# Rebalancing of the DVE peak and rounding work and of the last ternary weight signs around the per-unit transform

A Trainium2 kernel in raw Bass, reviewed for correctness before it was run.

## The reference

~~~python
import numpy as np
import jax
import jax.numpy as jnp
def _softmax(x, axis=-1):
    return jax.nn.softmax(x, axis=axis)
def _gelu(x):
    return jax.nn.gelu(x, approximate=True)
def _silu(x):
    return jax.nn.silu(x)
def _sigmoid(x):
    return jax.nn.sigmoid(x)
def _layernorm(x, axis=-1, eps=1e-05):
    m = jnp.mean(x, axis=axis, keepdims=True)
    v = jnp.var(x, axis=axis, keepdims=True)
    return (x - m) / jnp.sqrt(v + eps)
def _scatter_add(tgt, idx, src, axis=0):
    return tgt.at[idx].add(src)
def _segment_sum(src, seg, n):
    return jax.ops.segment_sum(src, seg, n)
kernel_name = 'mk_flamingo_gated_d1_seqx_r4_b1c8b3'
def setup_inputs(seed: int=0):
    np.random.seed(seed)
    _w = jnp.asarray
    def _rec_inputs():
        import jax
        import jax.numpy as jnp
        _rk = jax.random.key(seed)
        x = 7.22e-05 + 1 * jax.random.normal(jax.random.fold_in(_rk, 1), (16, 128, 512), jnp.float32)
        _lenS = 128 - jax.random.randint(jax.random.fold_in(_rk, 7), (16,), 0, max(1, 128 // 4) + 1, jnp.int32)
        _lenS2 = 128 - jax.random.randint(jax.random.fold_in(_rk, 8), (16,), 0, max(1, 128 // 4) + 1, jnp.int32)
        _ctx_512P = jax.random.normal(jax.random.fold_in(_rk, 11), (16, 16, 128), jnp.float32)
        _ctx_512c = jax.random.dirichlet(jax.random.fold_in(_rk, 511), 0.3 * jnp.ones((16,), jnp.float32), (16, 128))
        _ctx_512t = jnp.einsum('bsk,bkd->bsd', _ctx_512c, _ctx_512P)
        _ctx_512t = _ctx_512t * jax.lax.rsqrt(jnp.mean(jnp.square(_ctx_512t)) + 1e-12) * 0.953939
        ctx_512 = -0.000514642 + 1.00011 * (_ctx_512t + 0.3 * jax.random.normal(jax.random.fold_in(_rk, 611), (16, 128, 128), jnp.float32))
        _g = jax.random.normal(jax.random.fold_in(_rk, 9001), (2, 1), jnp.float32)
        _g = jnp.sign(_g) * jnp.maximum(jnp.abs(_g), 1.0) + (_g == 0) * 1.0
        g_xattn = _g[0]
        g_ffn = _g[1]
        return (x, ctx_512, g_xattn, g_ffn)
    x, ctx_512, g_xattn, g_ffn = _rec_inputs()
    def _L0_xattn_setup():
        import jax, jax.numpy as jnp
        import numpy as np
        import math
        NUM_Q_HEADS = 32
        NUM_KV_HEADS = 8
        key = jax.random.key(seed)
        k1, k2, k3 = jax.random.split(key, 3)
        B, S, E = (2, 512, 512)
        kv_E = NUM_KV_HEADS * (E // NUM_Q_HEADS)
        q = jax.random.normal(k1, (B, S, E), dtype=jnp.float32)
        k = jax.random.normal(k2, (B, S, kv_E), dtype=jnp.float32)
        v = jax.random.normal(k3, (B, S, kv_E), dtype=jnp.float32)
        return {'q': q, 'k': k, 'v': v}
    _L0_xattn_all = _L0_xattn_setup()
    _L0_xattn_in = {k: v for k, v in _L0_xattn_all.items() if k in ()}
    del _L0_xattn_all
    def _L0_ffn_setup():
        import jax, jax.numpy as jnp
        import numpy as np
        EPS = 1e-05
        def fwht(x):
            orig_shape = x.shape
            n = orig_shape[-1]
            x = x.reshape(-1, n)
            h = 1
            while h < n:
                x = x.reshape(-1, n // (2 * h), 2, h)
                a, b = (x[:, :, 0, :], x[:, :, 1, :])
                x = jnp.stack([a + b, a - b], axis=2).reshape(-1, n)
                h *= 2
            return (x * (1.0 / np.sqrt(n))).reshape(orig_shape)
        def act_quant(x):
            scale = 127.0 / jnp.clip(jnp.max(jnp.abs(x), axis=-1, keepdims=True), EPS)
            q = jnp.clip(jnp.round(x * scale), -128.0, 127.0) / scale
            return x + jax.lax.stop_gradient(q - x)
        def weight_quant(w):
            scale = jnp.clip(jnp.mean(jnp.abs(w)), EPS)
            q = jnp.clip(jnp.round(w / scale), -1.0, 1.0) * scale
            return w + jax.lax.stop_gradient(q - w)
        def h_bitlinear(x, w):
            xq = act_quant(fwht(x))
            wq = weight_quant(w)
            return jnp.einsum('bsh,oh->bso', xq, wq)
        key = jax.random.key(seed)
        k1, k2, k3, k4 = jax.random.split(key, 4)
        H, I = (512, 2048)
        B, S = (2, 512)
        hidden_states = jax.random.normal(k1, (B, S, H), dtype=jnp.float32)
        w_gate = jax.random.normal(k2, (I, H), dtype=jnp.float32) * 0.02
        w_up = jax.random.normal(k3, (I, H), dtype=jnp.float32) * 0.02
        w_down = jax.random.normal(k4, (H, I), dtype=jnp.float32) * 0.02
        return {'hidden_states': hidden_states, 'w_gate': w_gate, 'w_up': w_up, 'w_down': w_down}
    _L0_ffn_all = _L0_ffn_setup()
    _L0_ffn_in = {k: v for k, v in _L0_ffn_all.items() if k in ('w_gate', 'w_up', 'w_down')}
    del _L0_ffn_all
    return {'x': x, 'ctx_512': ctx_512, 'g_xattn': g_xattn, 'g_ffn': g_ffn, 'L0_ffn_w_gate': _L0_ffn_in['w_gate'], 'L0_ffn_w_up': _L0_ffn_in['w_up'], 'L0_ffn_w_down': _L0_ffn_in['w_down']}
def reference(x, ctx_512, g_xattn, g_ffn, L0_ffn_w_gate, L0_ffn_w_up, L0_ffn_w_down):
    import jax
    import jax.numpy as jnp
    def _L0_xattn_ref(q, k, v):
        import jax, jax.numpy as jnp
        import numpy as np
        import math
        NUM_Q_HEADS = 32
        NUM_KV_HEADS = 8
        B, S, E = q.shape
        H, KV = (NUM_Q_HEADS, NUM_KV_HEADS)
        D = E // H
        G = H // KV
        scale = math.sqrt(D)
        qh = q.reshape(B, S, KV, G, D).transpose(0, 2, 3, 1, 4)
        kh = k.reshape(B, S, KV, D).transpose(0, 2, 1, 3)
        vh = v.reshape(B, S, KV, D).transpose(0, 2, 1, 3)
        scores = jnp.einsum('bkgsd,bktd->bkgst', qh, kh) / scale
        weights = jax.nn.softmax(scores, axis=-1)
        out = jnp.einsum('bkgst,bktd->bkgsd', weights, vh)
        return out.transpose(0, 3, 1, 2, 4).reshape(B, S, E)
    def _L0_ffn_ref(hidden_states, w_gate, w_up, w_down):
        import jax, jax.numpy as jnp
        import numpy as np
        EPS = 1e-05
        def fwht(x):
            orig_shape = x.shape
            n = orig_shape[-1]
            x = x.reshape(-1, n)
            h = 1
            while h < n:
                x = x.reshape(-1, n // (2 * h), 2, h)
                a, b = (x[:, :, 0, :], x[:, :, 1, :])
                x = jnp.stack([a + b, a - b], axis=2).reshape(-1, n)
                h *= 2
            return (x * (1.0 / np.sqrt(n))).reshape(orig_shape)
        def act_quant(x):
            scale = 127.0 / jnp.clip(jnp.max(jnp.abs(x), axis=-1, keepdims=True), EPS)
            q = jnp.clip(jnp.round(x * scale), -128.0, 127.0) / scale
            return x + jax.lax.stop_gradient(q - x)
        def weight_quant(w):
            scale = jnp.clip(jnp.mean(jnp.abs(w)), EPS)
            q = jnp.clip(jnp.round(w / scale), -1.0, 1.0) * scale
            return w + jax.lax.stop_gradient(q - w)
        def h_bitlinear(x, w):
            xq = act_quant(fwht(x))
            wq = weight_quant(w)
            return jnp.einsum('bsh,oh->bso', xq, wq)
        gate = h_bitlinear(hidden_states, w_gate)
        up = h_bitlinear(hidden_states, w_up)
        return h_bitlinear(jax.nn.silu(gate) * up, w_down)
    x = x + jnp.tanh(g_xattn[0]) * _L0_xattn_ref(_layernorm(x, axis=-1), ctx_512, ctx_512)
    x = x + jnp.tanh(g_ffn[0]) * _L0_ffn_ref(_layernorm(x, axis=-1), L0_ffn_w_gate, L0_ffn_w_up, L0_ffn_w_down)
    return x
_drawn_inputs = setup_inputs
def setup_inputs(seed=0):
    import zlib
    import numpy as np
    out = dict(_drawn_inputs(seed))
    spreads = {}
    factors = {}
    for name, (base, spread) in spreads.items():
        noise = np.random.default_rng([zlib.crc32(name.encode()), seed]).standard_normal(out[name].shape)
        drawn = base * np.exp(spread * noise) if base else spread * noise
        out[name] = jnp.asarray(drawn.astype(out[name].dtype))
    for name, factor in factors.items():
        out[name] = (out[name] * factor).astype(out[name].dtype)
    return out
~~~

## The kernel before

This version passed the check below.

Parts that the change does not touch are left out, as marked.

~~~python
from contextlib import ExitStack
import concourse.bass as bass
from concourse import mybir
F32 = mybir.dt.float32
F32R = mybir.dt.float32r
BF16 = mybir.dt.bfloat16
ALU = mybir.AluOpType
ACT = mybir.ActivationFunctionType
AX_X = mybir.AxisListType.X
P = 128
NB = 16
E = 512
NKV, G, D = 8, 4, 16
NH = NKV * G
HALF = NH // 2
ROWS = 2 * D
SLOT = 32
QUARTERS = 4
LEAD = 7
CHUNK = 4
I = 2048
NC = I // P
NJ = E // P
UB = 4
NU = NB // UB
UT = UB * P
T8 = P // NC
NG = UT // T8
NCH = 12
NGU = 8
GS = 3
CH = 2048
EPS = 1e-5
MAGIC = 12582912.0
C_E = float(E) ** -0.5
C_I = float(I) ** -0.5
QMAX = 127.0
# ... lines 38 to 46 left out
def reach(eng, sem, value):
    if not isinstance(value, int) or value > 0:
        eng.wait_ge(sem, value)
def reach_apart(eng, past, *pairs):
# ... lines 51 to 54 left out
def flamingo_block(nc, x, k_t, v, w, gates, ident, had, had16, g_mask, g_mask_t, t_mask, out):
    with ExitStack() as ctx:
        def sb(name, shape, dt):
            return ctx.enter_context(nc.sbuf_tensor(name, shape, dt))
        sems = {}
        def sem(name):
            if name not in sems:
                sems[name] = ctx.enter_context(nc.semaphore(name))
            return sems[name]
        ps = ctx.enter_context(nc.psum_tensor("ps", [P, 8, 512], F32))
        x_all = sb("x_all", [P, NB, E], F32)
        wst = sb("wst", [P, 25600], F32)
        with nc.sbuf_tensor("reg", [P, 16384], F32) as reg:
            pass
        y_split = nc.sbuf_tensor("y_split", [P, 8, 512], F32R)
        y_split = ctx.enter_context(y_split)
        reg_rest = sb("reg_rest", [P, 12288], F32)
        scratch4k = sb("scratch4k", [P, 1024], F32)
        tern = wst[:, 0:NCH * CH // 2].bitcast(BF16)
        tern_gu = tern[:, 0:8 * CH].rearrange("p (k m j o) -> p k m j o", k=NGU, m=2, j=NJ)
        tern_d = tern[:, 8 * CH:12 * CH].rearrange("p (c e) -> p c e", c=NC)
        DOWN_AT = (14336, 15360, 0, 2048, 1024, 4096, 5120, 6144)
        RAW_AT = (0, 1, 2, 3, 4, 5, 6, 11, 12, 13, 14, 15, 7, 8, 9, 10)
        def w_half(h):
            if h >= 2 * NGU:
                return reg[:, DOWN_AT[h - 2 * NGU]:DOWN_AT[h - 2 * NGU] + CH // 2]
            return wst[:, CH // 2 * RAW_AT[h] + 1024:CH // 2 * RAW_AT[h] + 1024 + CH // 2]
        def loaded(eng, h):
            if h < 2 * NGU:
                eng.wait_ge(sem(f"w_in{h // 2}"), 32)
            else:
# ... lines 86 to 110 left out
        X = wst[:, 12288:20480].rearrange("p (g c t) -> p g c t", g=NG, c=NC)
# ... lines 112 to 116 left out
        RING = 4
# ... lines 118 to 120 left out
        Z = reg_rest[:, 4096:12288].rearrange("p (g a) -> p g a", g=NG)
# ... lines 122 to 139 left out
        shift = sb("shift", [P, 2 + UB], F32)
        mhalf = sb("mhalf", [P, 1], F32)
        r_sum = sb("r_sum", [P, 2, HALF], F32)
        tg = sb("tg", [P, 2], F32)
        graw = sb("graw", [P, 2], F32)
        part = sb("part", [P, 2 * NCH], F32)
        wsum = sb("wsum", [P, 3], F32)
        wsc = sb("wsc", [P, 3], F32)
        magics = sb("magics", [P, 2], F32)
        m_magic, p_magic = magics[:, 0:1], magics[:, 1:2]
        w_inv = sb("w_inv", [P, 3], F32)
        wsd_tg = sb("wsd_tg", [P, 1], F32)
        f_max = sb("f_max", [P, 8], F32)
        diag = sb("diag", [P, P], F32)
        q_sc = diag[0:NG, :].rearrange("g (t c) -> g t c", c=NC)
        m8u = sb("m8u", [P, T8], F32)
        q_b = sb("q_b", [P, 512], BF16)
        su = sb("su", [NG, 2, T8], F32)
        mz = sb("mz", [P, NG], F32)
        cz = sb("cz", [NG, 6, T8], F32)
        sel_of = mz[:, 0:2]
        z_sc = sb("z_sc", [P, NG], F32)
        f_sel = sb("f_sel", [P, UB, T8], F32)
        f_toks = sb("f_toks", [P, 2, UB], F32)
        f_tok, f_tok_last = f_toks[:, 0, :], f_toks[:, 1, :]
        C_BANKS = 2
        M_BANK = ps[:, 6, 0:256].bitcast(BF16)
        def row_banks(r):
            return 2 * (r % 3) if r < LEAD else 0
        FIRST_TURN, FIRST_HAD, SECOND_TURN = (0, 3, 6, 9), (2, 5, 8, 11), (6, 9, 12, 15)
        INPUT_PEAK, INPUT_ROUND = {3: 0, 6: 1, 9: 2, 12: 3}, {4: 0, 7: 1, 10: 2, 13: 3}
        PEAKS = {5: 0, 8: 1, 11: 2}
        Y_BANKS, Z_BANKS = (4, 5, 3), (6, 7)
        LAST_DVE, LAST_ACT = (0, 2, 4, 6), (1, 3, 5, 7)
        AHEAD = 11
        KEPT_FILL = {14: (11, 16)}
        LAST_PEAKS = {5: 0, 7: 1, 9: 2, 11: 3, 13: 4, 14: 5}
        KEPT_OUT = {3: 1, 5: 2, 6: 3}
        DOWN_TO, KEPT_TO, LAST_TO = (7, 4, 5, 2), (0, 1, 2, 6), (7, 0, 1, 2)
        ABS_DVE = {b: (3 * b,) for b in range(5)}
        ABS_ACT = {**{b: (3 * b + 1, 3 * b + 2) for b in range(5)}, 5: (15,)}
        SHIFT = {7: (0, 1), 8: (2,), 9: (3, 4), 10: (5,), 11: (6, 7), 12: (8,), 13: (9, 10), 14: (11,), 15: (12, 13)}
        SIGN = {8: (0, 1), 9: (2,), 10: (3, 4), 11: (5,), 12: (6, 7), 13: (8,), 14: (9, 10), 15: (11,)}
        SIGN_LAST = {3: 21, 5: 22, 7: 23}
        SIGN_LATE = {2: 12, 3: 13, 5: 14, 6: 15}
        DOWN_ACT, DOWN_DVE = {0: 16, 1: 18, 4: 20, 5: 22}, {0: 17, 2: 19, 4: 21, 5: 23}
        EARLY_TURN = {7: 0, 9: 1, 11: 2, 13: 3}
        EARLY_HAD = {8: 0, 10: 1, 12: 2, 14: 3}
        EARLY_SECOND = {9: 0, 11: 1, 13: 2, 15: 3}
        MIDDLE = 6
        FIRST_DMA = 5
        SECOND_UNIT = {13: (0, 1), 15: (2, 3)}
        FRONTS = {5: 0, 7: 1, 9: 2, 11: 3}
        G_PLACE = 5
        ROUND_ACT = {9: 0, 11: 1}
        G_BANKS = (0, 2)
        U_BANKS = (1, 3, 6)
        T_BANK = ps[:, 7, :]
        O_BANK = ps[:, 6, :]
        block = ctx.enter_context(nc.Block())
        def attention(step):
            for b in range(17):
                step(b)
        def exists(n):
            return 0 <= n < NB
        def m_count(n):
            return 16 * len(range(FIRST_DMA + (n - FIRST_DMA) % 2, n + 1, 2))
        def m_ready(eng, n):
            if n < FIRST_DMA:
                eng.wait_ge(sem("mt_done"), n + 1)
            else:
                eng.wait_ge(sem(f"m_in{n % 2}"), m_count(n))
        @block.sync
        def _(sp):
            def load_keys(c):
# ... lines 215 to 237 left out
            load_values(1)
            for c in range(NGU):
                for h in (2 * c, 2 * c + 1):
                    sp.dma_start(w_half(h).rearrange("p (j o) -> p j o", j=NJ),
                                 w[:, 0:2 * NJ * I].rearrange("p (m j k o) -> m k p j o", m=2, j=NJ, k=NGU)[h % 2, h // 2]
                                 ).then_inc(sem(f"w_in{c}"), 16)
            load_down(16)
# ... lines 245 to 282 left out
            def turn(u, p, q2, q=q_z):
                if u < NU - 1 and p < 2:
                    sp.wait_ge(sem("rounded_act"), 2 * u + p + 1)
                elif u < NU - 1:
# ... lines 287 to 311 left out
        def _(pool):
# ... lines 313 to 381 left out
            def shift_weights(h):
                m = h % 2 if h < 2 * NGU else 2
                if h == 0 or h == 2 * NGU:
                    pool.wait_ge(sem("inv_done"), 1 + h // (2 * NGU))
                pool.tensor_scalar(w_half(h), w_half(h), w_inv[:, m:m + 1], MAGIC, ALU.mult, ALU.add
                                   ).then_inc(sem("shifted"), 1)
# ... lines 388 to 444 left out
            def front(u, tb):
                n, h, xo = Index(u.reg, UB * u.const + tb, UB), E // 2, x_turn[tb % 2]
                if u.reg is None and n.const == UB:
                    pool.wait_ge(sem("abs_act"), 11 + 4)
                reach(pool, sem("f_ap"), n.times(1, 1))
# ... lines 450 to 457 left out
                pool.tensor_tensor(x4[:, :, 1, :], b4[:, :, 0, :], b4[:, :, 1, :], ALU.subtract).then_inc(sem("f_b2"), 1)
            for h in range(14, 2 * NGU):
                shift_weights(h)
            front_scales(Index(None, 1))
            front(Index(None, 1), 0)
            for h in range(2 * NGU, 2 * NCH):
                shift_weights(h)
            def scale(u):
# ... lines 466 to 480 left out
        def _(pe):
# ... lines 482 to 491 left out
            def quarter(b, j):
# ... lines 493 to 508 left out
                if exists(n):
# ... lines 510 to 514 left out
                    for m, i in enumerate(other):
# ... lines 516 to 521 left out
                        last.then_inc(sem("rows_done"), 1)
                if exists(b) and c > 0:
                    if j == 0:
                        m_ready(pe, b)
# ... lines 526 to 528 left out
            def weigh(n, kvh):
                if not exists(n):
                    return
                if kvh == 0 and n % CHUNK == 0:
                    pe.wait_ge(sem("v_set"), n // CHUNK + 1)
                pe.wait_ge(sem("exp_done"), QUARTERS * n + 2 * kvh + 2)
                reach(pe, sem("oev_done"), 2 * n + kvh)
                if kvh == 0 and exists(n + 3):
                    pe.wait_ge(sem("qt_done"), n + 4)
                if kvh == 1 and n + 1 < FIRST_DMA:
                    pe.wait_ge(sem("mt_done"), n + 2)
                if kvh == 1 and n == MIDDLE:
                    pe.wait_ge(sem("wsum_done"), 1)
                for l in range(4):
# ... lines 543 to 545 left out
            def turn_out(n, kvh):
# ... lines 547 to 549 left out
                reach(pe, sem("fin_done"), 2 * n + kvh)
                if kvh == 0 and n + 1 in EARLY_HAD:
                    pe.wait_ge(sem("f_hc"), EARLY_HAD[n + 1] + 1)
                if kvh == 1 and n + 1 in EARLY_SECOND:
                    pe.wait_ge(sem("f_sg"), EARLY_SECOND[n + 1] + 1)
                if kvh == 0 and n + 1 in EARLY_TURN:
                    pe.wait_ge(sem("f_xt"), EARLY_TURN[n + 1] + 1)
                for g in range(G):
                    last = pe.transpose(T_BANK[:, P * g:P * g + P], o_t[kvh][:, P * g:P * g + P], ident_f[:, :])
                last.then_inc(sem("to_done"), 1)
            def partial_sums():
                pe.wait_ge(sem("oev_done"), 2 * MIDDLE + 1)
                pe.wait_ge(sem("abs_act"), 11)
                pe.wait_ge(sem("abs_dve"), 5)
                pe.matmul(O_BANK[:, 256:256 + 2 * NGU], ones_f[:, :], part[:, 0:2 * NGU], start=True, stop=True
                          ).then_inc(sem("psum_done"), 1)
            def turn_max(n):
# ... lines 567 to 637 left out
            def down_sum():
                pe.wait_ge(sem("fin_done"), 2 * NB)
                pe.wait_ge(sem("abs_act"), 11 + 4)
                pe.wait_ge(sem("abs_dve"), 5 + 4)
                pe.matmul(T_BANK[:, 0:8], ones_f[:, :], part[:, 2 * NGU:2 * NCH], start=True, stop=True).then_inc(sem("wsum_pe"), 1)
            def first_turn(n, tb):
                reach(pe, sem("f_b2"), n.times(2, 2))
# ... lines 645 to 648 left out
            def first_had(n, bank=1):
                reach(pe, sem("f_xt"), n.times(1, 1))
                reach(pe, sem("f_qf"), n.times(1, 0 if bank == 1 and (n.reg is not None or n.const >= UB) else -1))
                for j in range(NJ):
                    last = pe.matmul(ps[:, bank, P * j:P * j + P], xn_t[:, P * j:P * j + P], had_f[:, :],
                                     start=True, stop=True)
                last.then_inc(sem("f_h"), 1)
            def second_turn(n, tb):
                reach(pe, sem("f_dg"), n.times(2, 2))
                reach(pe, sem("f_sg"), n.times(1))
                if tb == 0:
                    reach(pe, sem("f_su"), n.times(1) if n.reg is None and n.const == 0 else
                          (n.const // UB if n.reg is None else n.reg + n.const // UB))
                pe.matmul(ps[:, 2, 256:256 + P], ones_f[:, :], diag[:, :], start=True, stop=True)
# ... lines 663 to 685 left out
            def quantise_input(u, step):
                for tb in range(UB):
# ... lines 688 to 691 left out
                    if step == SECOND_TURN[tb]:
                        second_turn(batch(u, tb), tb)
            def rows(u, chain, ob, m, name, banks, used):
                n = len(banks)
                if ob >= n:
                    pe.wait_ge(sem(used), u.times(NC, ob + 1 - n))
                elif chain is not None and banks[ob] > 5:
                    pe.wait_ge(sem("z_out"), chain.times(16, 16))
                for j in range(NJ):
                    last = pe.matmul(ps[:, banks[ob % n], :], tern_gu[:, ob // 2, m, j, P * (ob % 2):P * (ob % 2) + P],
                                     q1_t[:, j, :], start=(j == 0), stop=(j == NJ - 1))
                last.then_inc(sem(name), 1)
            def gate_up(u, chain=None, first=False):
                for tb in range(UB):
                    reach(pe, sem(f"q1_in{tb}"), u.times(16, 16))
                for ob in range(NC):
                    if ob == 1:
                        reach(pe, sem("f_sg"), u.times(UB, UB))
                        if not first:
                            reach(pe, sem("f_su"), u.times(1, 1))
                    if first and ob == 1:
                        weigh(NB - 1, 1)
                        turn_out(NB - 1, 0)
                    if first and ob == 2:
                        pe.wait_ge(sem("oev_done"), 2 * NB)
                        turn_out(NB - 1, 1)
                        pe.wait_ge(sem("exp_done"), QUARTERS * NB)
                        early_groups()
                    if first and ob == 8:
                        down_sum()
                    if first and ob % 2 == 0:
                        pe.wait_ge(sem("signed"), ob + 2)
                    if ob < NC - 1:
                        rows(u, chain, ob, 0, "g_done", G_BANKS, "gs_done")
                    if chain is not None and ob == 7:
                        chain_back(chain)
                    if ob == NC - 2:
                        rows(u, chain, NC - 1, 0, "g_done", G_BANKS, "gs_done")
                    rows(u, chain, ob, 1, "u_done", U_BANKS, "h_done")
                    if chain is not None and ob == 4:
                        reach_apart(pe, sem("ones_set"),
                                    (sem("mz_done"), chain.times(8, 8)),
                                    (sem("y_low"), chain.times(16, 16)))
                        pe.transpose(ps[0:NG, 4, 0:P], mz[:, :], ident_f[:, :]).then_inc(sem("c_t1"), 1)
            def chain_back(u):
                reach_apart(pe, sem("ones_set"), (sem("c_qs"), u.times(2, 2)))
                pe.transpose(ps[:, 5, 0:NG], diag[0:NG, :], ident_f[0:NG, 0:NG])
                for tb in range(UB):
                    last = pe.matmul(ps[:, 5, NG + T8 * tb:NG + T8 * tb + T8], gmt[:, tb, :], cz[:, 4, :],
                                     start=True, stop=True)
                last.then_inc(sem("c_t2"), 1)
            def transform(u, nxt):
                reach(pe, sem("h_done"), u.times(NC, NC))
                for s in range(18):
                    if s < 16:
                        if s > 2:
                            pe.wait_ge(sem("y_low"), u.times(16, s - 2))
                        for k in range(4):
                            last = pe.matmul(ps[:, Y_BANKS[s % 3], P * k:P * k + P],
                                             X[:, 4 * s + k, :, :].rearrange("p c t -> p (c t)"), had_f[:, :],
                                             start=True, stop=True)
                        last.then_inc(sem("a2_done"), 1)
                    if s > 1:
                        z = s - 2
                        reach(pe, sem("y_low"), u.times(16, z + 1))
                        if z > 1:
                            pe.wait_ge(sem("z_out"), u.times(16, z - 1))
                        elif z == 0:
                            pe.wait_ge(sem("had16_set"), 1)
                            pe.wait_ge(sem("su_kept"), u.times(1, 1))
                        pe.matmul(ps[:, Z_BANKS[z % 2], :], had16_r[:, :], y_high[z % RING],
                                  start=True, stop=False)
                        pe.matmul(ps[:, Z_BANKS[z % 2], :], had16_r[:, :], y_low[z % RING],
                                  start=False, stop=True).then_inc(sem("b2_done"), 1)
                        if nxt is None and z in KEPT_FILL:
                            project_kept(0, *KEPT_FILL[z])
                    if nxt is not None:
# ... lines 769 to 774 left out
            def project(u):
                pe.wait_ge(sem("signed"), 2 * NCH)
                for tb in range(UB):
                    reach(pe, sem(f"turned{tb}"), u.times(32, 32))
# ... lines 779 to 782 left out
                    product(DOWN_TO[tb], tb, q2_t, 0, NC).then_inc(sem("d_done"), 1)
                reach(pe, sem("out_done"), u.times(UB, UB - 1))
            def project_kept(tb, first=0, end=NC):
                pe.wait_ge(sem(f"turned{tb}"), 32 * (NU - 1))
                last = product(KEPT_TO[tb], tb, q2_kept, first, end)
                if end == NC:
                    last.then_inc(sem("d_done"), 1)
            def project_last(u):
                for tb in range(UB):
                    pe.wait_ge(sem(f"turned{tb}"), 32 * NU)
                    if tb == 0:
                        pe.wait_ge(sem("z_out"), 16 * NU)
                    else:
                        pe.wait_ge(sem("out_done"), UB * (NU - 2) + tb)
                    product(LAST_TO[tb], tb, q2_last, 0, NC).then_inc(sem("d_done"), 1)
            pe.wait_ge(sem("exp_done"), QUARTERS * NB - 1)
            pe.wait_ge(sem("max_done"), 2 * QUARTERS * NB)
            gate_up(Index(None, 0), first=True)
            pe.wait_ge(sem("fin_done"), 2 * NB)
            pe.wait_ge(sem("f_su"), 1)
            with pe.Fori(0, NU - 2) as i:
                transform(Index(i, 0), Index(i, 1))
                gate_up(Index(i, 1), Index(i, 0))
                project(Index(i, 0))
            kept_u, last_u = Index(None, NU - 2), Index(None, NU - 1)
            transform(kept_u, last_u)
            gate_up(last_u, kept_u)
            pe.wait_ge(sem("gs_done"), last_u.times(NC, NC - 1))
            project_kept(0, 0, AHEAD)
            transform(last_u, None)
            project_kept(1, 0, 3)
            pe.wait_ge(sem("mz_done"), last_u.times(8, 9))
            pe.wait_ge(sem("y_low"), last_u.times(16, 16))
            pe.transpose(ps[0:NG, 4, 0:P], mz[:, :], ident_f[:, :]).then_inc(sem("c_t1"), 1)
            project_kept(1, 3, 12)
            chain_back(last_u)
            project_kept(1, 12, NC)
            project_kept(2)
            pe.wait_ge(sem("z_out"), 16 * NU - 1)
            project_kept(3)
            project_last(last_u)
        @block.scalar
        def _(act):
            act.dma_start(x_all[:, 1, :], x[1]).then_inc(sem("x_one"), 16)
            act.wait_ge(sem("ones_set"), 1)
            act.copy(q_b[:, 0:1], ones_f[:, 0:1]).then_inc(sem("woken"), 1)
            act.wait_ge(sem("ident_in"), 16)
            act.dma_start(x_all[:, 2:4, :], x[2:4].rearrange("b t e -> t b e")).then_inc(sem("x_in0"), 16)
            act.copy(ident_b[:, :], ident_f[:, :]).then_inc(sem("identb_set"), 1)
            def exp(n, j):
                if not exists(n):
                    return
                c = QUARTERS * n + j
                act.wait_ge(sem("cols_done"), c + 1)
                reach(act, sem("pv_done"), 2 * n + j // 2 - 1)
                bank = C_BANKS + 2 * (j % 2)
                act.activation(probs[:, 2 * j:2 * j + 2, :], ps[:, bank:bank + 2, :], ACT.Exp,
                               scale=D ** -0.5).then_inc(sem("exp_done"), 1)
            def copy_out(n, kvh):
                if not exists(n):
                    return
                act.wait_ge(sem("pv_done"), 2 * n + kvh + 1)
                reach(act, sem("to_done"), 2 * n + kvh - 1)
# ... lines 846 to 865 left out
            absolute.count = 0
            def sign(h):
                act.wait_ge(sem("shifted"), h + 1)
                reach(act, sem("signed"), h // 2 if h < 2 * NGU else h // 2 + 5)
                act.activation(t_half(h), w_half(h), ACT.Sign, bias=m_magic[:, :]).then_inc(sem("signed"), 1)
            def normalise_q(n):
                if not exists(n):
# ... lines 873 to 886 left out
            def step(b):
# ... lines 888 to 898 left out
                for h in SIGN.get(b, ())[0:1]:
                    sign(h)
                exp(b, 2)
                copy_out(b, 0)
# ... lines 903 to 908 left out
                for h in SIGN.get(b, ())[1:]:
                    sign(h)
                if b == 6:
                    round_had16()
# ... lines 913 to 951 left out
            def input_pieces(u, s):
                for tb in range(UB):
# ... lines 954 to 957 left out
                    if s == SECOND_TURN[tb]:
                        feed_second(batch(u, tb), tb)
            def rounding(u, p):
                z = Z[:, 8 * p:8 * p + 8, :]
                reach(act, sem("z_scaled"), u.times(8, p + 1))
                act.activation(z, z, ACT.Identity, bias=p_magic[:, :]).then_inc(sem("lifted"), 1)
                reach(act, sem("lifted"), u.times(2, p + 1))
                act.activation(q_z[:, 8 * p:8 * p + 8, :], z, ACT.Identity, bias=m_magic[:, :]).then_inc(sem("rounded_act"), 1)
            def evacuate(u, nxt):
                for s in range(18):
                    if s < 16:
                        reach(act, sem("a2_done"), u.times(16, s + 1))
                        if nxt is None and s < 2:
                            act.wait_ge(sem(f"turned{s}"), 32 * (NU - 1))
                        if s >= RING:
                            act.wait_ge(sem("b2_done"), u.times(16, s - RING + 1))
                        act.copy(y_high[s % RING], ps[:, Y_BANKS[s % 3], :]).then_inc(sem("y_out"), 1)
                    if s > 1:
                        z = s - 2
                        reach(act, sem("b2_done"), u.times(16, z + 1))
                        if nxt is None:
                            if z < 4:
                                act.wait_ge(sem("rounded_act"), 2 * (NU - 2) + z // 2 + 1)
                            else:
                                act.wait_ge(sem("rounded"), 6 * (NU - 2) + z // 2 - 1)
                        act.copy(Z[:, 4 * z:4 * z + 4, :].rearrange("p g a -> p (g a)"),
                                 ps[:, Z_BANKS[z % 2], :]).then_inc(sem("z_out"), 1)
                    if nxt is not None:
                        input_pieces(nxt, s)
            for ob in range(NC):
                silu(Index(None, 0), ob)
                if ob == 6:
                    apply(Index(None, 1), 0)
                if ob in DOWN_ACT:
                    absolute(DOWN_ACT[ob])
                if ob in SIGN_LATE:
                    sign(SIGN_LATE[ob])
                if 10 <= ob < 15:
                    sign(2 * NGU + ob - 10)
            for u in range(NU - 2):
                evacuate(Index(None, u), Index(None, u + 1))
                for ob in range(NC):
                    silu(Index(None, u + 1), ob)
                    if ob in ROUND_ACT:
                        rounding(Index(None, u), ROUND_ACT[ob])
                    if u == 0 and ob in SIGN_LAST:
                        sign(SIGN_LAST[ob])
                apply(Index(None, u + 2), 0)
                act.wait_ge(sem("d_done"), UB * (u + 1))
            kept_u, last_u = Index(None, NU - 2), Index(None, NU - 1)
            evacuate(kept_u, last_u)
            for ob in range(NC):
                silu(last_u, ob)
                if ob in ROUND_ACT:
                    rounding(kept_u, ROUND_ACT[ob])
            evacuate(last_u, None)
            act.wait_ge(sem("c_sc"), NU)
            for p in LAST_ACT:
                for g in range(8 * p, 8 * p + 8):
                    last = act.activation(Z[:, g, :], Z[:, g, :], ACT.Copy, scale=z_sc[:, g:g + 1])
                last.then_inc(sem("last_act"), 1)
        @block.vector
        def _(dve):
            dve.memset(kpad[0][:, :, :, :], 0.0).then_inc(sem("k_zero"), 1)
            dve.memset(kpad[1][:, :, :, :], 0.0).then_inc(sem("k_zero"), 1)
            def selectors():
                dve.wait_ge(sem("ident_in"), 16)
                strips = ident_f.rearrange("p (i s) -> p i s", i=4)
                for a in range(2):
                    dve.tensor_reduce(sel_of[:, a:a + 1], strips[:, :, 3 * a:3 * a + 3], mybir.AxisListType.XY, ALU.add
# ... lines 1028 to 1041 left out
            def statistics_q(n):
# ... lines 1043 to 1046 left out
                elif n == 1:
                    dve.wait_ge(sem("x_one"), 16)
                elif n == 2 or n % 4 == 0:
                    dve.wait_ge(sem(f"x_in{n // 4}"), 16)
                par = n % 2
# ... lines 1052 to 1128 left out
            def middle():
                dve.wait_ge(sem("psum_done"), 1)
                dve.tensor_reduce(wsum[:, 0:2], O_BANK[:, 256:256 + 2 * NGU].rearrange("p (c m) -> p m c", m=2),
                                  AX_X, ALU.add).then_inc(sem("wsum_done"), 1)
                dve.wait_ge(sem("wsum_done"), 1)
# ... lines 1134 to 1148 left out
            def front_statistics(u, tb):
                n = batch(u, tb)
                if tb == 0:
                    if u.reg is None and u.const == 1:
                        dve.wait_ge(sem("f_sh"), UB)
                    else:
# ... lines 1155 to 1162 left out
                dve.wait_ge(sem("f_c"), n.times(4, 2))
                dve.reciprocal(f_max[:, 2:3], f_max[:, 1:2]).then_inc(sem("f_c"), 1)
                dve.tensor_scalar(f_max[:, 4:6], wsc[:, 0:2], f_max[:, 1:2], C_E, ALU.mult, ALU.mult
                                  ).then_inc(sem("f_c"), 1)
                dve.wait_ge(sem("f_c"), n.times(4, 4))
                dve.tensor_scalar(q_int, ps[:, bank, :], f_max[:, 2:3], MAGIC, ALU.mult, ALU.add
                                  ).then_inc(sem("f_qf"), 1)
            def input_round(u, tb):
                n = batch(u, tb)
                dve.wait_ge(sem("f_qf"), n.times(1, 1))
                reach(dve, sem("f_t2"), n.times(1))
                reach(dve, sem(f"q1_in{(tb - 1) % UB}"), u.times(16, 16 if tb > 0 else 0))
                dve.tensor_scalar(q_b[:, :], q_int, MAGIC, None, ALU.subtract).then_inc(sem("f_qb"), 1)
                dve.tensor_scalar(diag[:, :], ident_f[:, :], f_max[:, 4:5], None, ALU.mult).then_inc(sem("f_dg"), 1)
                dve.tensor_scalar(m8u[:, :], t8m[:, :], f_max[:, 5:6], None, ALU.mult).then_inc(sem("f_dg"), 1)
            def input_scales(n):
                reach(dve, sem("f_t2"), n.times(1, 1))
                reach(dve, sem("f_sg"), n.times(1, 1))
                dve.tensor_reduce(su[:, 0, :], ps[0:NG, 2, 384:384 + UB * T8].rearrange("g (b t) -> g t b", b=UB),
                                  AX_X, ALU.add).then_inc(sem("f_su"), 1)
            def low(u, s):
                reach(dve, sem("y_out"), u.times(16, s + 1))
                dve.tensor_tensor(y_low[s % RING], ps[:, Y_BANKS[s % 3], :], y_high[s % RING].bitcast(F32), ALU.subtract
                                  ).then_inc(sem("y_low"), 1)
            def split_and_inputs(prev, u):
                for s in range(16):
                    low(prev, s)
                    if s in INPUT_PEAK:
                        input_peak(batch(u, INPUT_PEAK[s]))
                    if s in INPUT_ROUND:
                        input_round(u, INPUT_ROUND[s])
                    if s in PEAKS:
                        peak(prev, PEAKS[s])
                input_scales(batch(u, UB - 1))
                peak(prev, 3)
                peak(prev, 4)
            def gate(u, ob):
                reach(dve, sem("g_done"), u.times(NC, ob + 1))
                reach(dve, sem("h_done"), u.times(NC, ob + 1 - GS))
                dve.tensor_tensor(gs[ob % GS], ps[:, G_BANKS[ob % 2], :], s_row, ALU.mult).then_inc(sem("gs_done"), 1)
            def hidden(u, ob):
                reach(dve, sem("silu_done"), u.times(NC, ob + 1))
                reach(dve, sem("u_done"), u.times(NC, ob + 1))
                dve.tensor_tensor(X[:, :, ob, :], ps[:, U_BANKS[ob % 3], :].rearrange("p (g t) -> p g t", g=NG),
                                  gs[ob % GS].rearrange("p (g t) -> p g t", g=NG), ALU.mult).then_inc(sem("h_done"), 1)
            def keep_scales(u):
                dve.wait_ge(sem("f_su"), u.times(1, 1))
                dve.tensor_copy(su[:, 1, :], su[:, 0, :]).then_inc(sem("su_kept"), 1)
                dve.wait_ge(sem("su_kept"), u.times(1, 1))
            def peak(u, q):
                peak_of(u, 8 * q, 8 * q + 8)
            def peak_of(u, g0, g1):
                reach(dve, sem("z_out"), u.times(16, g1 // 4))
                dve.tensor_reduce(mz[:, g0:g1], Z[:, g0:g1, :], AX_X, ALU.max,
                                  apply_absolute_value=True).then_inc(sem("mz_done"), 1)
            def chain(u):
                c = sem("c_step")
                dve.wait_ge(sem("c_t1"), u.times(1, 1))
                dve.tensor_reduce(cz[:, 0, :], ps[0:NG, 4, 0:P].rearrange("g (t c) -> g t c", c=NC), AX_X, ALU.max
                                  ).then_inc(c, 1)
                dve.wait_ge(c, u.times(4, 1))
                dve.tensor_tensor(cz[:, 1, :], cz[:, 0, :], su[:, 1, :], ALU.mult).then_inc(c, 1)
                dve.wait_ge(c, u.times(4, 2))
# ... lines 1226 to 1233 left out
            def chain_end(u, f_tok=f_tok):
# ... lines 1235 to 1239 left out
                dve.tensor_reduce(f_tok[:, :], f_sel[:, :, :], AX_X, ALU.add).then_inc(sem("c_f"), 1)
            def rounding(u, p, q=q_z):
                dve.wait_ge(sem("z_scaled"), u.times(8, p + 1))
                dve.tensor_scalar(q[:, 8 * p:8 * p + 8, :], Z[:, 8 * p:8 * p + 8, :], MAGIC, MAGIC,
# ... lines 1244 to 1258 left out
            maximum(1, 1)
            statistics_q(3)
            maximum(1, 2)
            for b in range(NB):
                step(b)
            def gates_and_chain(u, prev, more=False):
                reach(dve, sem("a2_done"), u.times(16))
                for ob in range(NC):
                    gate(u, ob)
                    if ob == 1 and prev is None:
                        dve.wait_ge(sem("signed"), 12)
                    if prev is not None and ob == 7:
                        chain_end(prev)
                    if ob > 0:
                        hidden(u, ob - 1)
                    if prev is None:
                        if ob in DOWN_DVE:
                            absolute(DOWN_DVE[ob])
                        if ob == 0:
                            finish(NB - 1, 0)
                        if ob == 1:
                            finish(NB - 1, 1)
                            dve.wait_ge(sem("gm_done"), 1)
                            dve.tensor_copy(su[:, 0, :], ps[0:NG, G_PLACE, 0:T8]).then_inc(sem("f_su"), 1)
                        if ob == 8:
                            down_scale()
                    else:
                        if ob < 3:
                            peak(prev, 5 + ob)
                        if ob == 5:
                            chain(prev)
                        if 12 <= ob < 14:
                            rounding(prev, ob - 10)
                        if more and ob >= 14:
                            rounding(prev, ob - 10)
                hidden(u, NC - 1)
            gates_and_chain(Index(None, 0), None)
            dve.wait_ge(sem("x1_done0"), NB)
            dve.wait_ge(sem("x1_done1"), NB)
            with dve.Fori(0, NU - 2) as i:
                keep_scales(Index(i, 0))
                split_and_inputs(Index(i, 0), Index(i, 1))
                gates_and_chain(Index(i, 1), Index(i, 0), more=True)
                rounding(Index(i, 0), 6)
                rounding(Index(i, 0), 7)
                for tb in range(UB):
                    front_statistics(Index(i, 2), tb)
                dve.wait_ge(sem("c_f"), Index(i, 0).times(1, 1))
                for tb in range(UB):
                    output(Index(i, 0), tb)
            kept_u, u = Index(None, NU - 2), Index(None, NU - 1)
            keep_scales(kept_u)
            split_and_inputs(kept_u, u)
            gates_and_chain(u, kept_u)
            keep_scales(u)
            for s in range(16):
                low(u, s)
                if s < 4:
                    rounding(kept_u, s + 4, q_kept)
                if s in LAST_PEAKS:
                    peak(u, LAST_PEAKS[s])
            peak(u, 6)
            peak_of(u, 56, 60)
            peak_of(u, 60, 64)
            for tb in range(UB):
                dve.wait_ge(sem(f"turned{tb}"), 32 * (NU - 1))
            chain(u)
            dve.wait_ge(sem("c_f"), NU - 1)
            output(kept_u, 0, f_tok, KEPT_TO)
            chain_end(u, f_tok_last)
            dve.wait_ge(sem("c_sc"), NU)
            for p in range(8):
                z = Z[:, 8 * p:8 * p + 8, :]
                if p in LAST_ACT:
                    dve.wait_ge(sem("last_act"), LAST_ACT.index(p) + 1)
                else:
# ... lines 1335 to 1346 left out
def _features(a):
    s = a.shape[:-1]
    n = len(s)
    a = a.reshape(s + (2, 4, G, D))
    return a.transpose(tuple(range(n)) + (n + 3, n, n + 2, n + 1)).reshape(s + (E,))
def _features_back(a):
    s = a.shape[:-1]
    n = len(s)
    a = a.reshape(s + (D, 2, G, 4))
    return a.transpose(tuple(range(n)) + (n + 1, n + 3, n + 2, n)).reshape(s + (E,))
# ... lines 1357 to 1361 left out
def kernel(**inputs):
# ... lines 1363 to 1388 left out
    args = [nc.dram_tensor(n, a.shape, mybir.dt.from_np(a.dtype), kind="ExternalInput").ap()
            for n, a in arrays.items()]
    out = nc.dram_tensor("out", (NB, P, E), F32, kind="ExternalOutput").ap()
# ... lines 1392 to 1395 left out
~~~

## The change

The change evens out the vector and scalar engines' load around the transform. The first peak of each unit but the last is split into two four-group reductions at transform steps 2 and 5, so every unit now raises `mz_done` nine times and both PE waits use `times(9, 9)`. The DVE roundings move one gate block later, with the remainder run after the last hidden block. On the scalar engine, the sign of down-weight half 20 moves from block 14 to block 15, and a wait on `signed` guards the reuse of its raw buffer by the transform.

~~~diff
--- before.py
+++ after.py
@@ -167,9 +167,9 @@
         def row_banks(r):
             return 2 * (r % 3) if r < LEAD else 0
         FIRST_TURN, FIRST_HAD, SECOND_TURN = (0, 3, 6, 9), (2, 5, 8, 11), (6, 9, 12, 15)
         INPUT_PEAK, INPUT_ROUND = {3: 0, 6: 1, 9: 2, 12: 3}, {4: 0, 7: 1, 10: 2, 13: 3}
-        PEAKS = {5: 0, 8: 1, 11: 2}
+        HALF_PEAKS, PEAKS = {2: 0, 5: 1}, {8: 1, 11: 2}
         Y_BANKS, Z_BANKS = (4, 5, 3), (6, 7)
         LAST_DVE, LAST_ACT = (0, 2, 4, 6), (1, 3, 5, 7)
         AHEAD = 11
         KEPT_FILL = {14: (11, 16)}
@@ -179,8 +179,9 @@
         ABS_DVE = {b: (3 * b,) for b in range(5)}
         ABS_ACT = {**{b: (3 * b + 1, 3 * b + 2) for b in range(5)}, 5: (15,)}
         SHIFT = {7: (0, 1), 8: (2,), 9: (3, 4), 10: (5,), 11: (6, 7), 12: (8,), 13: (9, 10), 14: (11,), 15: (12, 13)}
         SIGN = {8: (0, 1), 9: (2,), 10: (3, 4), 11: (5,), 12: (6, 7), 13: (8,), 14: (9, 10), 15: (11,)}
+        SIGN_END = {10: 0, 11: 1, 12: 2, 13: 3, 15: 4}
         SIGN_LAST = {3: 21, 5: 22, 7: 23}
         SIGN_LATE = {2: 12, 3: 13, 5: 14, 6: 15}
         DOWN_ACT, DOWN_DVE = {0: 16, 1: 18, 4: 20, 5: 22}, {0: 17, 2: 19, 4: 21, 5: 23}
         EARLY_TURN = {7: 0, 9: 1, 11: 2, 13: 3}
@@ -729,9 +730,9 @@
                         rows(u, chain, NC - 1, 0, "g_done", G_BANKS, "gs_done")
                     rows(u, chain, ob, 1, "u_done", U_BANKS, "h_done")
                     if chain is not None and ob == 4:
                         reach_apart(pe, sem("ones_set"),
-                                    (sem("mz_done"), chain.times(8, 8)),
+                                    (sem("mz_done"), chain.times(9, 9)),
                                     (sem("y_low"), chain.times(16, 16)))
                         pe.transpose(ps[0:NG, 4, 0:P], mz[:, :], ident_f[:, :]).then_inc(sem("c_t1"), 1)
             def chain_back(u):
                 reach_apart(pe, sem("ones_set"), (sem("c_qs"), u.times(2, 2)))
@@ -810,9 +811,9 @@
             pe.wait_ge(sem("gs_done"), last_u.times(NC, NC - 1))
             project_kept(0, 0, AHEAD)
             transform(last_u, None)
             project_kept(1, 0, 3)
-            pe.wait_ge(sem("mz_done"), last_u.times(8, 9))
+            pe.wait_ge(sem("mz_done"), last_u.times(9, 9))
             pe.wait_ge(sem("y_low"), last_u.times(16, 16))
             pe.transpose(ps[0:NG, 4, 0:P], mz[:, :], ident_f[:, :]).then_inc(sem("c_t1"), 1)
             project_kept(1, 3, 12)
             chain_back(last_u)
@@ -991,10 +992,11 @@
                 if ob in DOWN_ACT:
                     absolute(DOWN_ACT[ob])
                 if ob in SIGN_LATE:
                     sign(SIGN_LATE[ob])
-                if 10 <= ob < 15:
-                    sign(2 * NGU + ob - 10)
+                if ob in SIGN_END:
+                    sign(2 * NGU + SIGN_END[ob])
+            act.wait_ge(sem("signed"), 2 * NCH - len(SIGN_LAST))
             for u in range(NU - 2):
                 evacuate(Index(None, u), Index(None, u + 1))
                 for ob in range(NC):
                     silu(Index(None, u + 1), ob)
@@ -1190,8 +1192,10 @@
                     if s in INPUT_PEAK:
                         input_peak(batch(u, INPUT_PEAK[s]))
                     if s in INPUT_ROUND:
                         input_round(u, INPUT_ROUND[s])
+                    if s in HALF_PEAKS:
+                        peak_of(prev, 4 * HALF_PEAKS[s], 4 * HALF_PEAKS[s] + 4)
                     if s in PEAKS:
                         peak(prev, PEAKS[s])
                 input_scales(batch(u, UB - 1))
                 peak(prev, 3)
@@ -1286,22 +1290,20 @@
                         if ob < 3:
                             peak(prev, 5 + ob)
                         if ob == 5:
                             chain(prev)
-                        if 12 <= ob < 14:
-                            rounding(prev, ob - 10)
-                        if more and ob >= 14:
-                            rounding(prev, ob - 10)
+                        if 13 <= ob < 15 or more and ob == 15:
+                            rounding(prev, ob - 11)
                 hidden(u, NC - 1)
             gates_and_chain(Index(None, 0), None)
             dve.wait_ge(sem("x1_done0"), NB)
             dve.wait_ge(sem("x1_done1"), NB)
             with dve.Fori(0, NU - 2) as i:
                 keep_scales(Index(i, 0))
                 split_and_inputs(Index(i, 0), Index(i, 1))
                 gates_and_chain(Index(i, 1), Index(i, 0), more=True)
-                rounding(Index(i, 0), 6)
-                rounding(Index(i, 0), 7)
+                for p in range(5, 8):
+                    rounding(Index(i, 0), p)
                 for tb in range(UB):
                     front_statistics(Index(i, 2), tb)
                 dve.wait_ge(sem("c_f"), Index(i, 0).times(1, 1))
                 for tb in range(UB):
~~~

## The check

The check is the build for the chip, then a run in the instruction-level simulator with its race detector on. The run must end, and the outputs must be finite and agree with the reference within bounds. The ways it can end:

A. it passes
B. a data race: two accesses to the same memory (SBUF, PSUM or DRAM) that nothing orders, a PSUM bank conflict among them
C. a semaphore race: a wait that different increments can meet, or an increment or clear that is not ordered with a wait and can change what the wait sees
D. deadlock or hang: instructions wait on each other for ever, whether the build finds the cycle, the simulator stops, or the run times out
E. NaN or inf turns up in an output or on the way
F. wrong values: finite, but they differ from the reference by more than the check allows
G. a read of memory that was never written or still holds another tile's data, or an access out of bounds
H. the build refuses the kernel: no space, an operand or instruction that the hardware rules do not allow, or a check of the builder such as low-precision accumulation
I. the chip stops the program with an error

## The review, before the run

**`mz_done` counts.** The only visible increment is in `peak_of`.
- Units 0 to 2 run `split_and_inputs`. That gives two half peaks, `PEAKS` 1 and 2, then `peak(prev, 3)` and `peak(prev, 4)`, then `peak(prev, 5 + ob)` for ob 0 to 2. The total is 2+2+2+3 = 9.
- The last unit gives six from `LAST_PEAKS`, `peak(u, 6)`, and two four-group calls, also 9.
- The PE waits are 9, 18 and 27 for units 0 to 2 through `chain.times(9, 9)`, and 36 through `last_u.times(9, 9)`. Each equals the running total exactly, so no transpose of `mz` can start with a column missing.
- Coverage is groups 0:4, 4:8, then 8:64 in eights. No column is skipped.

**Half peak at step 2.** `peak_of(prev, 0, 4)` waits for `z_out` at 16u+1.
- ACT raises that at its own s=2, after `b2_done` 16u+1.
- PE issues that matmul at s=2, needing `y_low` 16u+1 and `su_kept`. DVE has already produced both.
- The next DVE step, `low(prev, 3)`, waits for `y_out` 16u+4, which ACT issues after this same `z_out`. The new wait therefore adds no cycle.
- The second half waits for 16u+2, the old condition at the old step.

**Reuse of `mz`.** DVE passes `c_t1` in `chain(prev)` before any peak of the next unit, so the PE read of the old `mz` is finished. `sel_of` aliases `mz[:, 0:2]`, and its readers are not shown. At step 2 of unit 0, DVE is behind `y_out` and `z_out`. These follow ACT's and PE's attention work, and through `signed` 21 and `shifted` 21 they also follow Pool's shift of half 20.

**Moved sign.** `SIGN` has 12 entries, `SIGN_LATE` 4 and `SIGN_END` 5, so 21 signs are issued before `act.wait_ge(sem("signed"), 2 * NCH - len(SIGN_LAST))`, which asks for 24−3 = 21. The wait is reachable and exact.
- Signs still run in order 16 to 20, so the thresholds in `sign` hold. Half 20 asks for 15, which covers raw half 14 under its destination.
- Raw half 20 lies at `reg[1024:2048]`, inside the bytes of `y_split`. With the sign now after `silu(15)`, `a2_done` no longer proves that read complete.
- The new wait precedes every `act.copy(y_high...)`. DVE's `y_low` writes follow `y_out`, so they are covered transitively.
- PE needs at most `signed` 16 in the first `gate_up` and 24 in `project`. A later sign 20 blocks neither.

**Rounding schedule.**
- With `more`, p = 2, 3 and 4 run at ob 13, 14 and 15, then `range(5, 8)` runs 5, 6 and 7. That is six per unit, as before.
- Without `more`, p = 2 and 3 run at 13 and 14. The last loop's `s + 4` supplies 4 to 7 into `q_kept`.
- Order and totals of the roundings are unchanged, so ACT's wait `6 * (NU - 2) + z // 2 - 1` still names the right increment. `or`/`and` precedence is as intended.

**Buffers behind the rounding.**
- If `q_z` overlays raw halves 21 to 23, ACT signs those at ob 3, 5 and 7. DVE's write at ob 13 follows `hidden(u, 12)` and its `silu_done` wait, so it is ordered.
- ACT overwrites `Z` only after `d_done`, which needs `turned`, hence all roundings. The last unit has its own `rounded` waits.
- Moving p = 5 past `hidden(u, 15)` creates no cycle. The visible gate rows wait for `gs_done`, `h_done` and `z_out`, not for a rounding of that unit.

**PSUM, shapes, numerics.** No bank assignment changes. The half reduction has the same form as the existing `peak_of(u, 56, 60)`. A maximum over each group separately is unchanged by the split.

**Least trusted place.** The least trusted place is `chain.times(9, 9)` with the loop register. The multipliers visible on PE's register path were powers of two, and `Index.times` and `reach_apart` are not shown. The Trainium skill's PSUM page, "PSUM — Partial Sum Buffer", gives no concern here, since accumulation flags and banks are untouched. An unseen second reader of `mz_done` is the other residual risk.

Chances: A 91%, B 4%, C 1%, D 2%, E 0.3%, F 0.7%, G 0.3%, H 0.5%, I 0.2%.

Forecast: A

## The result

The version passed the check.

## An earlier try

An earlier version of this change failed with a data race:

~~~text
RaceCondition: Single-core race (core 0)
WRITE(y_split) without proper synchronization with prior op READ(reg) which is Activation instruction #192, but this WRITE is only synchronized with Activation instructions through #191.
Prior Instruction I-4253 : ACT Activation wait:S[signed]>=15 out=[dt.bfloat16@wst_set+20480:[[51200, 128], [1, 1024]]] in=[dt.float32@reg_set+1024:[[16384, 128], [1, 1024]], dt.float32@magics_set:[[2, 128], [1, 1]], 1, 0] func=ActivationFunctionType.Sign  update:S[signed]++1
Current Instruction I-4263 : ACT TensorCopy wait:S[a2_done]>=2 out=[dt.float32r@y_split_set+1024:[[4096, 128], [1, 512]]] in=[dt.float32@ps_set+2560:[[4096, 128], [1, 512]]]  update:S[y_out]++1
~~~

From that version to this one:

~~~diff
--- before.py
+++ after.py
@@ -989,18 +989,19 @@
                 silu(Index(None, 0), ob)
                 if ob == 6:
                     apply(Index(None, 1), 0)
                 if ob in DOWN_ACT:
                     absolute(DOWN_ACT[ob])
                 if ob in SIGN_LATE:
                     sign(SIGN_LATE[ob])
                 if ob in SIGN_END:
                     sign(2 * NGU + SIGN_END[ob])
+            act.wait_ge(sem("signed"), 2 * NCH - len(SIGN_LAST))
             for u in range(NU - 2):
                 evacuate(Index(None, u), Index(None, u + 1))
                 for ob in range(NC):
                     silu(Index(None, u + 1), ob)
                     if ob in ROUND_ACT:
                         rounding(Index(None, u), ROUND_ACT[ob])
                     if u == 0 and ob in SIGN_LAST:
                         sign(SIGN_LAST[ob])
                 apply(Index(None, u + 2), 0)
~~~

## Which parts matter

Each of these was run through the same check:

- the change without its part at lines 733 to 814 (from `(sem("mz_done"), chain.times(8, 8)),`) of the kernel before: failed with a data race ("RaceCondition: Single-core race (core 0) / READ(mz) without proper synchronization with prior op WRITE(mz) which is DVE instruction #407, but this READ is only synchronized with DVE instructions through #406. / Prior Instruction I-5814 : DVE TensorReduce wait:S[z_out]>=R[DVE_tmp_5661] out=[dt.float32@mz_set+56:[[64, 128], [1, 8]]] in=[dt.float32@reg_rest_set+11264:[[12288, 128], [128, 8], [1, 128]]] op=AluOpType.max axis=AxisListType.X apply_absolute_value=True  update:S[mz_done]++1")
- the change without its part at lines 995 to 996 (from `if 10 <= ob < 15:`) of the kernel before: passed the check

## Why

The change holds because its two riskiest edits come with matching semaphore counts. An earlier try and a run with a part left out show what happens when either is missing.

**`mz_done`.** PE transposes the whole of `mz`, so its wait must cover every DVE reduction into that tile.
- Units 0 to 2 now make nine: two from `HALF_PEAKS`, two from `PEAKS`, `peak(prev, 3)`, `peak(prev, 4)`, and `peak(prev, 5 + ob)` for ob 0 to 2.
- The last unit already made nine: six from `LAST_PEAKS`, `peak(u, 6)` and two four-group calls.
- The running totals are 9, 18, 27 and 36. `chain.times(9, 9)` gives the first three and `last_u.times(9, 9)` gives the fourth.

With the old waits kept, `chain.times(8, 8)` asks for 8, 16 and 24. That run failed with a race on `mz`. The unordered write is at `mz_set+56` and eight wide, reading `reg_rest_set+11264`. Since 4096 + 56·128 = 11264, these are groups 56 to 63, the last peak of a looped unit. The message puts the read one DVE instruction short, #406 against #407. That distance fits another wait: before this transpose PE's `u_done` row at ob 4 has waited on `h_done` for `hidden(u, 1)`, which DVE issues just before `peak(prev, 7)`. The distance therefore does not tell the unit; the old wait is one, two and three increments short in units 0, 1 and 2. The same left-out part holds the last unit's wait, which would be 33 of 36. That wait alone was not run.

**Raw half 20 under `y_high`.** `sign(20)` reads `reg[1024:2048]`, and `y_split` is allocated over `reg`.
- Before the change the sign ran at ob 14, ahead of `silu(15)`. PE's first `a2_done` follows `h_done` 16, which follows `silu_done` 16, so waiting on `a2_done` also covered the sign.
- `SIGN_END` moves it behind `silu(15)`, and that chain now ends one ACT instruction too early.
- The earlier try lacked the wait and failed there. Its prior op waits for `signed` at 15, which is 20 // 2 + 5, and reads `reg_set+1024`. The write waits for `a2_done` at 2 and reads `ps_set+2560`, bank 5, so it is the copy at s = 1 of unit 0. The detector saw ACT ordered only through #191, with the sign at #192.
- `act.wait_ge(sem("signed"), 2 * NCH - len(SIGN_LAST))` closes this. It asks for 21, and 12 + 4 + 5 = 21 signs are already issued. Asking for 24 would hang, because ACT issues signs 21 to 23 only after this wait (not run).

Leaving out the sign hunk, with sign 20 back at ob 14, passed. The new wait is therefore the price of the move, and nothing else in the change needs the move.

**Half peak at step 2.** `peak_of(prev, 0, 4)` waits for `z_out` 16u+1. ACT raises that at s = 2 after `b2_done`. The waits shown on PE's matmul there are `y_low` 16u+1, `had16_set` and `su_kept`, and DVE has already issued the instructions behind the first and the last. No cycle arises. Asking for a later z there could have blocked DVE ahead of a `low` that PE needs (not run).

**Roundings.** p = 2, 3 and 4 run at ob 13 to 15, then `range(5, 8)`, so looped units still make six in order. The final gate block runs 2 and 3, and `s + 4` supplies 4 to 7.

**Not settled.** No run isolates the rounding shift or the half-peak split with its waits adjusted; the two passing runs cover them only together. The bodies of `reach_apart`, `Index.times` and `silu` are left out, as are the readers of `sel_of`. No timing is shown.

## On a chip

The pass shows that the detector found every access ordered under its own rules; no chip run is shown. The Trainium skill's PSUM page says two engines on one bank and 32-partition quadrant at the same time collide even at different addresses, and nothing shown says whether the detector checks at that grain. The change assigns no new banks, but it shifts when the engines run, so it could alter which accesses coincide.

## The review in hindsight

The forecast of a pass was right. The step that decided it was comparing the moved sign with the chain that used to cover it: "With the sign now after `silu(15)`, `a2_done` no longer proves that read complete." That is exactly the race of the earlier try, at the same bytes, `reg[1024:2048]`. The review also counted 12 + 4 + 5 signs against the new wait and found 21 on both sides, so it was both sufficient and reachable.

The count of nine peaks per unit was the second decisive step. The run with the old waits shows that a count that falls short leaves the last peak unordered with PE's transpose.

The review gave least trust to `chain.times(9, 9)` with a loop register, because the helper bodies are left out. That was a fair reservation, and the passing run answers it. No real flaw stands out.

## What to carry to other kernels

When one instruction is split into two that raise the same semaphore, recount every wait on it for every trip, including the per-trip multiplier. Here one uncounted increment per unit left the last reduction racing with its reader.

When an instruction moves later in its engine's queue, find which later instruction's increment used to prove it complete. If the move passes that point, reuse of its operand needs another wait or an explicit drain that covers it, even when the later writer is on the same engine (TensorE apart), as on ACT here.
